# Order of the near-sum evict and scale steps inside the first head of stage_masks' Vector loop

A Trainium2 kernel in raw Bass, reviewed for correctness before it was run.

## The reference

~~~python
import numpy as np
import jax
import jax.numpy as jnp
def _softmax(x, axis=-1):
    return jax.nn.softmax(x, axis=axis)
def _gelu(x):
    return jax.nn.gelu(x, approximate=True)
def _silu(x):
    return jax.nn.silu(x)
def _sigmoid(x):
    return jax.nn.sigmoid(x)
def _layernorm(x, axis=-1, eps=1e-05):
    m = jnp.mean(x, axis=axis, keepdims=True)
    v = jnp.var(x, axis=axis, keepdims=True)
    return (x - m) / jnp.sqrt(v + eps)
def _scatter_add(tgt, idx, src, axis=0):
    return tgt.at[idx].add(src)
def _segment_sum(src, seg, n):
    return jax.ops.segment_sum(src, seg, n)
kernel_name = 'mk_adj_ffn_d1_adj_r2_6c1e4a'
def setup_inputs(seed: int=0):
    np.random.seed(seed)
    _w = jnp.asarray
    def _rec_inputs():
        import jax
        import jax.numpy as jnp
        _gk = jax.random.key(seed)
        x = -0.0002928 + 1 * jax.random.normal(jax.random.fold_in(_gk, 1), (2048, 512), jnp.float32)
        _a = jax.random.bernoulli(jax.random.fold_in(_gk, 2), 0.000976562, (2048, 2048))
        _af = _a.astype(jnp.float32)
        adj = _af
        return (x, adj)
    x, adj = _rec_inputs()
    def _L0_gnn_setup():
        import jax, jax.numpy as jnp
        import numpy as np
        N = 2048
        D_IN = 512
        H = 16
        DH = D_IN // H
        ALPHA = 0.2
        MASK_VAL = -65500.0
        key = jax.random.key(seed)
        ks = jax.random.split(key, 7)
        x = jax.random.normal(ks[0], (N, D_IN), dtype=jnp.float32)
        adj = jax.random.randint(ks[1], (N, N), 0, 2).astype(jnp.float32)
        s = 1.0 / np.sqrt(D_IN)
        W_seq = jax.random.normal(ks[2], (D_IN, D_IN), dtype=jnp.float32) * s
        a1 = jax.random.normal(ks[3], (DH,), dtype=jnp.float32) / np.sqrt(DH)
        a2 = jax.random.normal(ks[4], (DH,), dtype=jnp.float32) / np.sqrt(DH)
        W_out = jax.random.normal(ks[5], (D_IN, D_IN), dtype=jnp.float32) * s
        b_out = jax.random.normal(ks[6], (D_IN,), dtype=jnp.float32) * 0.01
        return {'x': x, 'adj': adj, 'W_seq': W_seq, 'a1': a1, 'a2': a2, 'W_out': W_out, 'b_out': b_out}
    _L0_gnn_all = _L0_gnn_setup()
    _L0_gnn_in = {k: v for k, v in _L0_gnn_all.items() if k in ('W_seq', 'a1', 'a2', 'W_out', 'b_out')}
    del _L0_gnn_all
    def _L0_ffn_setup():
        import jax, jax.numpy as jnp
        import numpy as np
        import math
        B, S, D = (2, 1024, 512)
        H = 16
        HD = D // H
        FFN = 1024
        E = 8
        TOP_K = 2
        CAP_FACTOR = 1.25
        EPS = 1e-06
        BASE = 10000.0
        CAP = max(math.ceil(B * S * TOP_K * CAP_FACTOR / E), 1)
        def _rmsnorm(x, w):
            rms = jax.lax.rsqrt(jnp.mean(x * x, axis=-1, keepdims=True) + EPS)
            return w * x * rms
        def _rope(x, cos, sin):
            xr = x[..., 0::2]
            xi = x[..., 1::2]
            c = cos[None, None]
            s_ = sin[None, None]
            out_r = xr * c - xi * s_
            out_i = xr * s_ + xi * c
            return jnp.stack([out_r, out_i], axis=-1).reshape(x.shape)
        def _mha(x, w_qkv, w_o):
            b, s, d = x.shape
            qkv = x @ w_qkv
            q, k, v = jnp.split(qkv, 3, axis=-1)
            to_heads = lambda z: z.reshape(b, s, H, HD).transpose(0, 2, 1, 3)
            q, k, v = (to_heads(q), to_heads(k), to_heads(v))
            theta = BASE ** (-2.0 * (jnp.arange(HD // 2, dtype=jnp.float32) / HD))
            freqs = jnp.arange(s, dtype=jnp.float32)[:, None] * theta[None, :]
            cos, sin = (jnp.cos(freqs), jnp.sin(freqs))
            q = _rope(q, cos, sin)
            k = _rope(k, cos, sin)
            scores = jnp.einsum('bhqd,bhkd->bhqk', q, k) / jnp.sqrt(jnp.float32(HD))
            causal = jnp.tril(jnp.ones((s, s), dtype=bool))
            scores = jnp.where(causal, scores, -jnp.inf)
            attn = jax.nn.softmax(scores, axis=-1)
            y = jnp.einsum('bhqk,bhkd->bhqd', attn, v)
            y = y.transpose(0, 2, 1, 3).reshape(b, s, d)
            return y @ w_o
        def _moe(x, w_router, w1, w2):
            b, s, d = x.shape
            t = b * s
            xf = x.reshape(t, d)
            logits = xf.astype(jnp.float32) @ w_router.astype(jnp.float32)
            probs = jax.nn.softmax(logits, axis=-1)
            g, eidx = jax.lax.top_k(probs, TOP_K)
            fg = g.reshape(t * TOP_K)
            fe = eidx.reshape(t * TOP_K)
            tok_of = jnp.arange(t * TOP_K) // TOP_K
            masked = jnp.where(fe[None, :] == jnp.arange(E)[:, None], fg[None, :], -jnp.inf)
            vals, idx = jax.lax.top_k(masked, CAP)
            valid = jnp.isfinite(vals)
            gates = jnp.where(valid, vals, 0.0)
            tok = tok_of[idx]
            xe = xf[tok]
            h = jax.nn.relu(jnp.einsum('ecd,edf->ecf', xe, w1))
            ye = jnp.einsum('ecf,efd->ecd', h, w2) * gates[..., None]
            y = jnp.zeros_like(xf).at[tok.reshape(-1)].add(ye.reshape(-1, d))
            return y.reshape(b, s, d)
        key = jax.random.key(seed)
        ks = jax.random.split(key, 6)
        sd = 0.02
        return {'x': jax.random.normal(ks[0], (B, S, D), jnp.float32), 'g1': jnp.ones((D,), jnp.float32), 'w_qkv': jax.random.normal(ks[1], (D, 3 * D), jnp.float32) * sd, 'w_o': jax.random.normal(ks[2], (D, D), jnp.float32) * sd, 'g2': jnp.ones((D,), jnp.float32), 'w_router': jax.random.normal(ks[3], (D, E), jnp.float32) * sd, 'w1': jax.random.normal(ks[4], (E, D, FFN), jnp.float32) * sd, 'w2': jax.random.normal(ks[5], (E, FFN, D), jnp.float32) * sd}
    _L0_ffn_all = _L0_ffn_setup()
    _L0_ffn_in = {k: v for k, v in _L0_ffn_all.items() if k in ('g1', 'w_qkv', 'w_o', 'g2', 'w_router', 'w1', 'w2')}
    del _L0_ffn_all
    return {'x': x, 'adj': adj, 'L0_gnn_W_seq': _L0_gnn_in['W_seq'], 'L0_gnn_a1': _L0_gnn_in['a1'], 'L0_gnn_a2': _L0_gnn_in['a2'], 'L0_gnn_W_out': _L0_gnn_in['W_out'], 'L0_gnn_b_out': _L0_gnn_in['b_out'], 'L0_ffn_g1': _L0_ffn_in['g1'], 'L0_ffn_w_qkv': _L0_ffn_in['w_qkv'], 'L0_ffn_w_o': _L0_ffn_in['w_o'], 'L0_ffn_g2': _L0_ffn_in['g2'], 'L0_ffn_w_router': _L0_ffn_in['w_router'], 'L0_ffn_w1': _L0_ffn_in['w1'], 'L0_ffn_w2': _L0_ffn_in['w2']}
def reference(x, adj, L0_gnn_W_seq, L0_gnn_a1, L0_gnn_a2, L0_gnn_W_out, L0_gnn_b_out, L0_ffn_g1, L0_ffn_w_qkv, L0_ffn_w_o, L0_ffn_g2, L0_ffn_w_router, L0_ffn_w1, L0_ffn_w2):
    import jax
    import jax.numpy as jnp
    def _L0_gnn_ref(x, adj, W_seq, a1, a2, W_out, b_out):
        import jax, jax.numpy as jnp
        import numpy as np
        N = 2048
        D_IN = 512
        H = 16
        DH = D_IN // H
        ALPHA = 0.2
        MASK_VAL = -65500.0
        seq = (x @ W_seq).reshape(N, H, DH)
        score1 = jnp.einsum('nhd,d->hn', seq, a1)
        score2 = jnp.einsum('nhd,d->hn', seq, a2)
        scores = score1[:, :, None] + score2[:, None, :]
        scores = jax.nn.leaky_relu(scores, negative_slope=ALPHA)
        scores = scores + (1.0 - adj)[None, :, :] * MASK_VAL
        attn = jax.nn.softmax(scores, axis=-1)
        hidden = jnp.einsum('hij,jhd->ihd', attn, seq).reshape(N, D_IN)
        hidden = hidden @ W_out + b_out
        return jax.nn.elu(hidden)
    def _L0_ffn_ref(x, g1, w_qkv, w_o, g2, w_router, w1, w2):
        import jax, jax.numpy as jnp
        import numpy as np
        import math
        B, S, D = (2, 1024, 512)
        H = 16
        HD = D // H
        FFN = 1024
        E = 8
        TOP_K = 2
        CAP_FACTOR = 1.25
        EPS = 1e-06
        BASE = 10000.0
        CAP = max(math.ceil(B * S * TOP_K * CAP_FACTOR / E), 1)
        def _rmsnorm(x, w):
            rms = jax.lax.rsqrt(jnp.mean(x * x, axis=-1, keepdims=True) + EPS)
            return w * x * rms
        def _rope(x, cos, sin):
            xr = x[..., 0::2]
            xi = x[..., 1::2]
            c = cos[None, None]
            s_ = sin[None, None]
            out_r = xr * c - xi * s_
            out_i = xr * s_ + xi * c
            return jnp.stack([out_r, out_i], axis=-1).reshape(x.shape)
        def _mha(x, w_qkv, w_o):
            b, s, d = x.shape
            qkv = x @ w_qkv
            q, k, v = jnp.split(qkv, 3, axis=-1)
            to_heads = lambda z: z.reshape(b, s, H, HD).transpose(0, 2, 1, 3)
            q, k, v = (to_heads(q), to_heads(k), to_heads(v))
            theta = BASE ** (-2.0 * (jnp.arange(HD // 2, dtype=jnp.float32) / HD))
            freqs = jnp.arange(s, dtype=jnp.float32)[:, None] * theta[None, :]
            cos, sin = (jnp.cos(freqs), jnp.sin(freqs))
            q = _rope(q, cos, sin)
            k = _rope(k, cos, sin)
            scores = jnp.einsum('bhqd,bhkd->bhqk', q, k) / jnp.sqrt(jnp.float32(HD))
            causal = jnp.tril(jnp.ones((s, s), dtype=bool))
            scores = jnp.where(causal, scores, -jnp.inf)
            attn = jax.nn.softmax(scores, axis=-1)
            y = jnp.einsum('bhqk,bhkd->bhqd', attn, v)
            y = y.transpose(0, 2, 1, 3).reshape(b, s, d)
            return y @ w_o
        def _moe(x, w_router, w1, w2):
            b, s, d = x.shape
            t = b * s
            xf = x.reshape(t, d)
            logits = xf.astype(jnp.float32) @ w_router.astype(jnp.float32)
            probs = jax.nn.softmax(logits, axis=-1)
            g, eidx = jax.lax.top_k(probs, TOP_K)
            fg = g.reshape(t * TOP_K)
            fe = eidx.reshape(t * TOP_K)
            tok_of = jnp.arange(t * TOP_K) // TOP_K
            masked = jnp.where(fe[None, :] == jnp.arange(E)[:, None], fg[None, :], -jnp.inf)
            vals, idx = jax.lax.top_k(masked, CAP)
            valid = jnp.isfinite(vals)
            gates = jnp.where(valid, vals, 0.0)
            tok = tok_of[idx]
            xe = xf[tok]
            h = jax.nn.relu(jnp.einsum('ecd,edf->ecf', xe, w1))
            ye = jnp.einsum('ecf,efd->ecd', h, w2) * gates[..., None]
            y = jnp.zeros_like(xf).at[tok.reshape(-1)].add(ye.reshape(-1, d))
            return y.reshape(b, s, d)
        x = x + _mha(_rmsnorm(x, g1), w_qkv, w_o)
        x = x + _moe(_rmsnorm(x, g2), w_router, w1, w2)
        return x
    x = x + _L0_gnn_ref(_layernorm(x, axis=-1), adj, L0_gnn_W_seq, L0_gnn_a1, L0_gnn_a2, L0_gnn_W_out, L0_gnn_b_out)
    x = x + _L0_ffn_ref(_layernorm(x, axis=-1)[None], L0_ffn_g1, L0_ffn_w_qkv, L0_ffn_w_o, L0_ffn_g2, L0_ffn_w_router, L0_ffn_w1, L0_ffn_w2)[0]
    return x
_drawn_inputs = setup_inputs
def setup_inputs(seed=0):
    import zlib
    import numpy as np
    out = dict(_drawn_inputs(seed))
    spreads = {'L0_ffn_g1': (1.0, 0.6), 'L0_ffn_g2': (1.0, 0.6)}
    factors = {'L0_gnn_b_out': 7.286,
     'L0_ffn_w_qkv': 7.635,
     'L0_ffn_w_o': 7.404,
     'L0_ffn_w_router': 8.0,
     'L0_ffn_w1': 8.0,
     'L0_ffn_w2': 8.0}
    for name, (base, spread) in spreads.items():
        noise = np.random.default_rng([zlib.crc32(name.encode()), seed]).standard_normal(out[name].shape)
        drawn = base * np.exp(spread * noise) if base else spread * noise
        out[name] = jnp.asarray(drawn.astype(out[name].dtype))
    for name, factor in factors.items():
        out[name] = (out[name] * factor).astype(out[name].dtype)
    return out
~~~

## The kernel before

This version deadlocked:

~~~text
DeadlockException: Deadlock detected!
simulate(): machine quiescent with 54 timeline(s) still parked — deadlock:
  core 0 I-1121: parked on SemWait { wait: SyncWait { sync_type: semaphore, id: 161, ant_name: Some("m_near_ready"), wait_mode: sem_ge_imm, wait_value: Some(4), wait_reg: None }, receive_overhead_ns: 0 }
  core 0 I-13916: parked on SemWait { wait: SyncWait { sync_type: semaphore, id: 96, ant_name: Some("barrier_Pool_Activation_PE_DVE_SP_gather"), wait_mode: sem_ge_imm, wait_value: Some(4), wait_reg: None }, receive_overhead_ns: 8 }
  core 0 I-1427: parked on SemWait { wait: SyncWait { sync_type: semaphore, id: 146, ant_name: Some("m_mask_ready"), wait_mode: sem_ge_imm, wait_value: Some(4), wait_reg: None }, receive_overhead_ns: 8 }
  core 0 I-1429: parked on DeviceAcquire { device: Engine { engine: Activation, component: WAIT_STAGE }, role: OTHER, parts: DeviceParts { mask: 65535, mode: 0 } }
  core 0 I-1431: parked on DeviceAcquire { device: Engine { engine: Activation, component: WAIT_STAGE }, role: OTHER, parts: DeviceParts { mask: 65535, mode: 0 } }
  core 0 I-1433: parked on DeviceAcquire { device: Engine { engine: Activation, component: WAIT_STAGE }, role: OTHER, parts: DeviceParts { mask: 65535, mode: 0 } }
  core 0 I-1435: parked on DeviceAcquire { device: Engine { engine: Activation, component: WAIT_STAGE }, role: OTHER, parts: DeviceParts { mask: 65535, mode: 0 } }
[cut]
~~~

Parts that the change does not touch are left out, as marked.

~~~python
from contextlib import ExitStack
import concourse.bass as bass
import numpy as np
from concourse import mybir
F32 = mybir.dt.float32
F32R = mybir.dt.float32r
BF16 = mybir.dt.bfloat16
I32 = mybir.dt.int32
U32 = mybir.dt.uint32
ALU = mybir.AluOpType
ACT = mybir.ActivationFunctionType
AX = mybir.AxisListType.X
ds = bass.ds
P = 128
N, D = 2048, 512
T = N // P
KD = D // P
H, DH = 16, 32
LN_EPS, RMS_EPS = 1e-5, 1e-6
ALPHA = 0.2
BANK = 512
class Stage:
# ... lines 23 to 29 left out
    def sb(self, name, shape, dt=F32):
        return self.ctx.enter_context(self.nc.sbuf_tensor(f"{self.name}_{name}", shape, dt))
    def ps(self, name, shape, dt=F32):
        return self.ctx.enter_context(self.nc.psum_tensor(f"{self.name}_{name}", shape, dt))
# ... lines 34 to 43 left out
def stage_sequence(nc, sem, keep, x, adj, w_seq, a1, a2):
    seq, adjT, s1, s2 = keep["seq"], keep["adjT"], keep["s1"], keep["s2"]
    with Stage(nc, "a") as st:
        X = keep["V"]
        xT = st.sb("xT", [P, KD, N])
        W = st.sb("w", [P, KD, D])
# ... lines 50 to 191 left out
BIG = float(2 ** 64)
def stage_factors(nc, sem, keep, uac_dram):
    s1, s2, ident = keep["s1"], keep["s2"], keep["ident"]
    fB, fD, bias, Dp = (keep[n] for n in ("B", "D", "bias", "Dp"))
    with Stage(nc, "f") as st:
# ... lines 197 to 200 left out
        M = st.sb("M", [P, H])
# ... lines 202 to 250 left out
                pe.transpose(p0[0:H, 0:P], pm[:, :], ident[:, :]).then_inc(pmT, 1)
                pe.wait_ge(link, 1)
                pe.wait_ge(dg_ready, 1)
                pe.matmul(p1[:, 0:H], ones[:, :], dg[:, :], start=True, stop=True).then_inc(M_full, 1)
                flat = uac[:, :, :, :].rearrange("p n h t -> p (n h t)")
                for n in range(6):
                    if n == 0:
                        pe.wait_ge(u_ready, 1)
                    if n == 2:
                        pe.wait_ge(exp_done, 1)
                    mm = pe.transpose(p2[:, n * P:(n + 1) * P], flat[:, n * P:(n + 1) * P], ident[:, :])
                mm.then_inc(turned, 1)
            @block.sync
            def _(sp):
                sp.wait_ge(rows_ready, 2)
                sp.dma_start(uac_dram.rearrange("n h (t q) -> (n h t) q", t=T).rearrange("(c r) q -> r c q", c=6),
                             rows[:, :, :]).then_inc(rows_out, 16)
                sp.wait_ge(rows_out, 16)
SPLITS = 3
TILE = 32
RELUS, MASKS = 2, 3
def stage_masks(nc, sem, keep, uac_dram, near_dram):
    seq, adjT, hT = keep["seq"], keep["adjT"], keep["hT"]
    fB, fD, bias, Dp = (keep[n] for n in ("B", "D", "bias", "Dp"))
    C = 2 * DH + 2
    with Stage(nc, "m") as st:
        ub = [st.sb(f"ub{i}", [P, N]) for i in range(2)]
        step = [st.sb(f"step{i}", [P, N], BF16) for i in range(RELUS)]
        mask = [st.sb(f"mask{i}", [P, N], BF16) for i in range(MASKS)]
        work = st.sb("work", [P, T * C])
        R = work[:, :].rearrange("p (t c) -> p t c", t=T)
        U = work[:, 0:2 * BANK].rearrange("p (n i) -> p n i", n=2)
        S = [st.sb(f"S{i}", [P, T, SPLITS, C], BF16) for i in range(2)]
        neg = [st.sb(f"neg{i}", [P, T, SPLITS, DH], BF16) for i in range(2)]
        den = [st.sb(f"den{i}", [P, T, TILE], BF16) for i in range(2)]
        scale, dscale, near = st.sb("scale", [P, 2, BANK]), st.sb("dscale", [P, BANK]), st.sb("near", [P, BANK])
        dsum = st.sb("dsum", [P, BANK])
        pick, pick3 = st.sb("pick", [P, 4, TILE]), st.sb("pick3", [SPLITS * H, H])
        rec = dsum
        idle = S[1][0:SPLITS * H, :, :, :].rearrange("p t s c -> p (t s c)")
        gd = [idle[:, 2 * BANK * i:2 * BANK * (i + 1)].bitcast(F32) for i in range(2)]
        crow = ub[1]
        bd = [st.ps(f"bd{i}", [P, 2 * BANK]) for i in range(2)]
        dn = [st.ps(f"dn{i}", [P, BANK]) for i in range(2)]
        db, spare = st.ps("db", [P, BANK]), st.ps("spare", [P, BANK])
        setup, link = sem("m_setup"), sem("m_link")
        u_in = [sem(f"m_u_in{i}") for i in range(2)]
        s_ready = [sem(f"m_s_ready{i}") for i in range(2)]
        step_ready, mask_ready, mask_free = (sem("m_" + n) for n in ("step", "mask_ready", "mask_free"))
        full = [sem(f"m_full{i}") for i in range(2)]
        taken = [sem(f"m_taken{i}") for i in range(2)]
        scale_in, dsum_ready, db_full, h_ready, h_sent = (
            sem("m_" + n) for n in ("scale_in", "dsum", "db", "h_ready", "h_sent"))
        crow_in, near_full, gd_ready, near_sum, near_ready, near_out = (
            sem("m_" + n) for n in ("crow_in", "near_full", "gd", "near_sum", "near_ready", "near_out"))
        gbank = [bd[1][:, 0:BANK], bd[1][:, BANK:2 * BANK], dn[1][:, :], spare[:, :]]
        GR = SPLITS * H
        SCALES = 16 * (2 * 5 + 1)
        with nc.Block() as block:
            @block.gpsimd
            def _(pool):
                pool.memset(pick[:, :, :], 1.0).then_inc(setup, 1)
                pool.memset(pick3[:, :], 0.0).then_inc(setup, 1)
                pool.memset(dscale[:, :], 0.0).then_inc(setup, 1)
                for r in range(2):
                    pool.memset(den[r][:, :, :], 0.0).then_inc(setup, 1)
                pool.wait_ge(setup, 5)
                pool.affine_select(out=pick[:, :, :], in_=pick[:, :, :], compare_op=ALU.is_ge, fill=0.0, base=0,
                                   pattern=[[-TILE, 4], [0, TILE]], channel_multiplier=1).then_inc(setup, 1)
                for s in range(SPLITS):
                    pool.affine_select(out=pick3[:, :], in_=pick3[:, :], compare_op=ALU.not_equal, fill=1.0,
                                       base=-H * s, pattern=[[-1, H]], channel_multiplier=1).then_inc(setup, 1)
                    pool.wait_ge(setup, 7 + s)
                pool.affine_select(out=pick[:, :, :], in_=pick[:, :, :], compare_op=ALU.is_ge, fill=0.0, base=5,
                                   pattern=[[TILE, 4], [0, TILE]], channel_multiplier=-1).then_inc(setup, 1)
            @block.sync
            def _(sp):
                def row(n, h):
                    return uac_dram[n, h:h + 1, :]
                def load_u(h):
                    if h >= 2:
                        sp.wait_ge(step_ready, (h - 1) * T)
                    if h == 1:
                        sp.wait_ge(near_sum, 4)
                    sp.dma_start(ub[h % 2][:, :], row(0, h).to_broadcast([P, N])).then_inc(u_in[h % 2], 16)
                def load_scales(h):
                    if h >= 1:
                        sp.wait_ge(h_ready, h)
                    else:
                        sp.wait_ge(setup, 10)
                    for n in range(2):
                        chunks = uac_dram[1 + n, h, :].rearrange("(c i) -> c i", c=4)
                        sp.dma_start(scale[:, n, :], chunks[:, None, :].to_broadcast([4, TILE, BANK])).then_inc(scale_in, 16)
                        for c in range(4):
                            q = TILE * c + SPLITS * n
                            sp.dma_start(dscale[q:q + SPLITS, :],
                                         chunks[c:c + 1, :].to_broadcast([SPLITS, BANK])).then_inc(scale_in, 16)
                    if h == 0:
                        sp.wait_ge(near_ready, 4)
                        sp.dma_start(near_dram, crow[0:H, :]).then_inc(near_out, 16)
                        sp.wait_ge(near_out, 16)
                    chunks = near_dram[h, :].rearrange("(c i) -> c i", c=4)
                    sp.dma_start(near[:, :], chunks[:, None, :].to_broadcast([4, TILE, BANK])).then_inc(scale_in, 16)
                def store(h):
                    sp.wait_ge(h_ready, h + 1)
                    for c in range(4):
                        sp.dma_start(hT[TILE * (h % 4):TILE * (h % 4 + 1), h // 4, c * BANK:(c + 1) * BANK],
                                     U[c * TILE:(c + 1) * TILE, 0, :]).then_inc(h_sent, 16)
                load_u(0)
                sp.dma_start(crow[0:H, :], uac_dram[2, :, :]).then_inc(crow_in, 16)
                load_scales(0)
                load_u(1)
                for h in range(H):
                    if h >= 1:
                        store(h - 1)
                        load_scales(h)
                    if h + 2 < H:
                        load_u(h + 2)
                store(H - 1)
                sp.wait_ge(h_sent, 64 * H)
            @block.scalar
            def _(act):
                for h in range(H):
                    act.wait_ge(u_in[h % 2], 16 * (h // 2) + 16)
                    for j in range(T):
                        n = h * T + j
                        if n >= RELUS:
                            act.wait_ge(mask_ready, n - RELUS + 1)
                        act.activation(step[n % RELUS][:, :], ub[h % 2][:, :], ACT.Relu, bias=bias[:, j, h:h + 1],
                                       scale=BIG).then_inc(step_ready, 1)
            @block.vector
            def _(dve):
                lk = Link(dve, link)
                def weigh(h):
                    sh = seq[:, :, h * DH:(h + 1) * DH]
                    for z, f in enumerate((fB, fD)):
                        col = f[:, :, h:h + 1]
                        dve.tensor_tensor(R[:, :, z * DH:(z + 1) * DH], sh, col.to_broadcast([P, T, DH]), ALU.mult)
                        last = dve.tensor_copy(R[:, :, 2 * DH + z:2 * DH + z + 1], col)
                    lk(last)
                def high(h, n):
                    lk(dve.tensor_copy(S[h % 2][:, :, n, :], R[:, :, :]))
                def remainder(h, n):
                    lk(dve.tensor_tensor(R[:, :, :], R[:, :, :], S[h % 2][:, :, n, :], ALU.subtract))
                def lowest(h):
                    lk(dve.tensor_tensor(S[h % 2][:, :, 2, :], R[:, :, :], S[h % 2][:, :, 1, :], ALU.subtract))
                def negate(h):
                    r = h % 2
                    dve.tensor_scalar(neg[r][:, :, :, :], S[r][:, :, :, DH:2 * DH], -1.0, None, ALU.mult)
                    dve.tensor_copy(den[r][:, :, 0:SPLITS], S[r][:, :, :, 2 * DH])
                    dve.tensor_scalar(den[r][:, :, SPLITS:2 * SPLITS], S[r][:, :, :, 2 * DH + 1], -1.0, None,
                                      ALU.mult).then_inc(s_ready[r], 1)
                def prepare(h, part):
                    if part == 0:
                        if h >= 2:
                            dve.wait_ge(h_sent, 64 * (h - 1))
                        weigh(h)
                        if h >= 2:
                            dve.wait_ge(full[h % 2], h // 2)
                        high(h, 0)
                    elif part == 1:
                        remainder(h, 0)
                        high(h, 1)
                    elif part == 2:
                        lowest(h)
                        negate(h)
                def take(h):
                    dve.wait_ge(full[h % 2], h // 2 + 1)
                    dve.wait_ge(scale_in, SCALES * (h + 1))
                    dve.tensor_tensor(dsum[:, :], dn[h % 2][:, :], dscale[:, :], ALU.mult).then_inc(dsum_ready, 1)
                    lk(dve.tensor_tensor(U[:, :, :], bd[h % 2][:, :].rearrange("p (n i) -> p n i", n=2),
                                         scale[:, :, :], ALU.mult))
                    dve.sem_inc(taken[h % 2], 1)
                    lk(dve.tensor_tensor(U[:, 0, :], U[:, 0, :], U[:, 1, :], ALU.add))
                def divide(h):
                    dve.wait_ge(db_full, h + 1)
                    lk(dve.tensor_tensor(rec[:, :], db[:, :], near[:, :], ALU.add))
                    lk(dve.reciprocal(rec[:, :], rec[:, :]))
                    dve.tensor_tensor(U[:, 0, :], U[:, 0, :], rec[:, :], ALU.mult).then_inc(h_ready, 1)
                def near_evict(c):
                    dve.wait_ge(near_full, c + 1)
                    dve.tensor_copy(gd[c % 2], gbank[c][0:GR, :]).then_inc(gd_ready, 1)
                def near_scale(c):
                    if c == 0:
                        dve.wait_ge(crow_in, 16)
                    dve.wait_ge(near_sum, c + 1)
                    cut = slice(c * BANK, (c + 1) * BANK)
                    dve.tensor_tensor(crow[0:H, cut], crow[0:H, cut], gbank[c][0:H, :], ALU.mult).then_inc(near_ready, 1)
                def mask_of(h, j):
                    n = h * T + j
                    dve.wait_ge(step_ready, n + 1)
                    if n >= MASKS:
                        dve.wait_ge(mask_free, n - MASKS + 1)
                    dve.tensor_tensor(mask[n % MASKS][:, :], step[n % RELUS][:, :], adjT[:, j, :],
                                      ALU.min).then_inc(mask_ready, 1)
                dve.wait_ge(setup, 10)
                for part in range(3):
                    prepare(0, part)
                for h in range(H):
                    for j in range(T):
                        if h == 0 and j in (1, 2):
                            near_evict(j - 1)
                        if h == 0 and j in (3, 4):
                            near_scale(j - 3)
                            near_evict(j - 1)
                        if h == 0 and j in (5, 6):
                            near_scale(j - 3)
                        if h >= 1 and j == 3:
                            take(h - 1)
                        if h >= 1 and j == 6:
                            divide(h - 1)
                        if h + 1 < H and j in (9, 11, 13):
                            prepare(h + 1, (j - 9) // 2)
                        mask_of(h, j)
                take(H - 1)
                divide(H - 1)
            @block.tensor
            def _(pe):
                def near_product(c):
                    for j in range(T):
                        mm = pe.matmul(gbank[c][0:GR, :], Dp[:, j, :, :].rearrange("p s h -> p (s h)"),
                                       adjT[:, j, c * BANK:(c + 1) * BANK], start=(j == 0), stop=(j == T - 1))
                    mm.then_inc(near_full, 1)
                def near_total(c):
                    pe.wait_ge(gd_ready, c + 1)
                    pe.matmul(gbank[c][0:H, :], pick3[:, :], gd[c % 2], start=True, stop=True).then_inc(near_sum, 1)
                def spread(out, lhs, rhs, c, **flags):
                    return pe.matmul(out[c * TILE:(c + 1) * TILE, :], lhs, rhs[:, c * BANK:(c + 1) * BANK], **flags)
                def total(h):
                    pe.wait_ge(dsum_ready, h + 1)
                    pe.matmul(db[:, :], pick[:, :, :].rearrange("p c d -> p (c d)"), dsum[:, :],
                              start=True, stop=True).then_inc(db_full, 1)
                pe.wait_ge(setup, 10)
                for c in range(4):
                    near_product(c)
                for c in range(4):
                    near_total(c)
                for h in range(H):
                    r = h % 2
                    pe.wait_ge(s_ready[r], h // 2 + 1)
                    if h >= 2:
                        pe.wait_ge(taken[r], h // 2)
                    if h == 1:
                        pe.wait_ge(near_ready, 4)
                    up, down = bd[r][:, 0:BANK], bd[r][:, BANK:2 * BANK]
                    for j in range(T):
                        n = h * T + j
                        first, last = j == 0, j == T - 1
                        for s in range(SPLITS):
                            for c in range(4):
                                spread(down, S[r][:, j, s, DH:2 * DH], adjT[:, j, :], c,
                                       start=(first and s == 0), stop=False)
                        pe.wait_ge(mask_ready, n + 1)
                        moving = mask[n % MASKS]
                        for s in range(SPLITS):
                            for c in range(4):
                                spread(up, S[r][:, j, s, 0:DH], moving, c,
                                       start=(first and s == 0), stop=(last and s == 2))
                        for s in range(SPLITS):
                            for c in range(4):
                                spread(down, neg[r][:, j, s, :], moving, c, start=False, stop=(last and s == 2))
                        for c in range(4):
                            mm = spread(dn[r], den[r][:, j, :], moving, c, start=first, stop=last)
                        mm.then_inc(mask_free, 1)
                        if h >= 1 and j == 5:
                            total(h - 1)
                    pe.wait_ge(mask_free, (h + 1) * T)
                    pe.sem_inc(full[r], 1)
                total(H - 1)
def stage_gnn_output(nc, sem, keep, x, w_out, b_out, g1, xe_dram):
    hT, X1, xgT, mv, rstd, ident = (keep[n] for n in ("hT", "X1", "xgT", "mv", "rstd", "ident"))
    with Stage(nc, "o") as st:
        W = st.sb("w", [P, KD, D])
        brow, grow = st.sb("brow", [P, D]), st.sb("grow", [P, D])
        Y = st.sb("y", [P, T, D])
        v = [st.sb(f"v{i}", [P, D]) for i in range(2)]
        low = [st.sb(f"low{i}", [P, D]) for i in range(2)]
        square = st.sb("square", [P, D])
        zeros = st.sb("zeros", [P, 4 * D])
        zeroed, cleared = sem("o_zeroed"), sem("o_cleared")
        stats = st.sb("stats", [P, T, 6])
        ve, sd, ms, rms = (st.sb(n, [P, T]) for n in ("ve", "sd", "ms", "rms"))
        ps_t = [st.ps(f"t{i}", [P, BANK]) for i in range(2)]
        ps_s = [st.ps(f"s{i}", [P, BANK]) for i in range(2)]
        x_in = [sem(f"o_x_in{i}") for i in range(4)]
        w_in, row_in = sem("o_w_in"), sem("o_row_in")
        link, full, low_ready, exp_ready, x1_ready = (sem("o_" + n) for n in ("link", "full", "low", "exp", "x1"))
        ve_ready, sd_ready, y_ready, ms_ready, xg_ready, t_full, t_ready = (
            sem("o_" + n) for n in ("ve", "sd", "y", "ms", "xg", "tf", "tr"))
        with nc.Block() as block:
            @block.sync
            def _(sp):
                sp.dma_start(W[:, :, :], w_out.rearrange("(k p) n -> p k n", p=P)).then_inc(w_in, 16)
                sp.dma_start(brow[:, :], b_out.partition_broadcast(P)).then_inc(row_in, 16)
                sp.dma_start(grow[:, :], g1.partition_broadcast(P)).then_inc(row_in, 16)
                xv = x.rearrange("(t p) d -> p t d", p=P)
                for c in range(4):
                    sp.dma_start(X1[:, 4 * c:4 * c + 4, :], xv[:, 4 * c:4 * c + 4, :]).then_inc(x_in[c], 16)
            @block.gpsimd
            def _(pool):
                pool.memset(zeros[:, :], 0.0).then_inc(zeroed, 1)
                pool.wait_ge(zeroed, 1)
                for c in range(EXPERTS * CAP // (4 * P)):
                    pool.dma_start(xe_dram[c * 4 * P:(c + 1) * 4 * P, :].rearrange("(p r) d -> p (r d)", r=4),
                                   zeros[:, :]).then_inc(cleared, 16)
                pool.wait_ge(cleared, 16 * (EXPERTS * CAP // (4 * P)))
            @block.scalar
            def _(act):
                for t in range(T):
                    act.wait_ge(low_ready, t + 1)
                    act.activation(low[t % 2][:, :], low[t % 2][:, :], ACT.Exp).then_inc(exp_ready, 1)
                act.wait_ge(ve_ready, 1)
                act.activation(sd[:, :], ve[:, :], ACT.Sqrt).then_inc(sd_ready, 1)
                for t in range(T):
                    act.wait_ge(y_ready, t + 1)
                    if t >= 1:
                        act.wait_ge(ms_ready, t)
                    act.activation(square[:, :], Y[:, t, :], ACT.Square, accum_out=ms[:, t:t + 1]).then_inc(ms_ready, 1)
                act.wait_ge(ve_ready, 2)
                act.activation(sd[:, :], ve[:, :], ACT.Sqrt).then_inc(sd_ready, 1)
                for t in range(T):
                    act.wait_ge(t_full, t + 1)
                    act.activation(xgT[:, :, t * P:(t + 1) * P],
                                   ps_t[t % 2][:, :].rearrange("p (k q) -> p k q", q=P), ACT.Copy).then_inc(t_ready, 1)
            @block.vector
            def _(dve):
                lk = Link(dve, link)
                dve.wait_ge(row_in, 32)
                def residual(t):
                    dve.wait_ge(exp_ready, t + 1)
                    if t % 4 == 0:
                        dve.wait_ge(x_in[t // 4], 16)
                    lk(dve.scalar_tensor_tensor(v[t % 2][:, :], v[t % 2][:, :], 0.0, low[t % 2][:, :], ALU.max, ALU.add))
                    lk(dve.scalar_tensor_tensor(X1[:, t, :], v[t % 2][:, :], -1.0, X1[:, t, :], ALU.add, ALU.add))
                    dve.bn_stats(stats[:, t, :], X1[:, t, :]).then_inc(x1_ready, 1)
                for t in range(T):
                    dve.wait_ge(full, t + 1)
                    lk(dve.tensor_tensor(v[t % 2][:, :], ps_s[t % 2][:, :], brow[:, :], ALU.add))
                    dve.tensor_scalar(low[t % 2][:, :], v[t % 2][:, :], 0.0, None, ALU.min).then_inc(low_ready, 1)
                    if t >= 1:
                        residual(t - 1)
                residual(T - 1)
                dve.wait_ge(x1_ready, T)
                for t in range(T):
                    last = dve.bn_aggr(mv[:, t, :], stats[:, t, :])
                lk(last)
                lk(dve.tensor_scalar(ve[:, :], mv[:, :, 1], LN_EPS, None, ALU.add))
                dve.sem_inc(ve_ready, 1)
                dve.wait_ge(sd_ready, 1)
                root_of_inverse(dve, lk, rstd, sd, ve)
                for t in range(T):
                    dve.tensor_scalar(Y[:, t, :], X1[:, t, :], mv[:, t, 0:1], rstd[:, t:t + 1],
                                      ALU.subtract, ALU.mult).then_inc(y_ready, 1)
                dve.wait_ge(ms_ready, T)
                lk(dve.tensor_scalar(ve[:, :], ms[:, :], 1.0 / D, RMS_EPS, ALU.mult, ALU.add))
                dve.sem_inc(ve_ready, 1)
                dve.wait_ge(sd_ready, 2)
                root_of_inverse(dve, lk, rms, sd, ve)
                for t in range(T):
                    dve.scalar_tensor_tensor(Y[:, t, :], Y[:, t, :], rms[:, t:t + 1], grow[:, :],
                                             ALU.mult, ALU.mult).then_inc(xg_ready, 1)
            @block.tensor
            def _(pe):
                def product(t):
                    if t == 0:
                        pe.wait_ge(w_in, 16)
                    if t >= 2:
                        pe.wait_ge(low_ready, t - 1)
                    for k in range(KD):
                        mm = pe.matmul(ps_s[t % 2][:, :], hT[:, k, t * P:(t + 1) * P], W[:, k, :],
                                       start=(k == 0), stop=(k == KD - 1))
                    mm.then_inc(full, 1)
                for t in range(T):
                    product(t)
                for t in range(T):
                    pe.wait_ge(xg_ready, t + 1)
                    if t >= 2:
                        pe.wait_ge(t_ready, t - 1)
                    for k in range(KD):
                        mm = pe.transpose(ps_t[t % 2][:, k * P:(k + 1) * P], Y[:, t, k * P:(k + 1) * P], ident[:, :])
                    mm.then_inc(t_full, 1)
EXPERTS, FFN, TOP, CAP = 8, 1024, 2, 640
ROWS = 3 * DH
NC = N // BANK
def stage_qkv(nc, sem, keep, w_qkv, cos, sin, parts_dram):
    xgT, V = keep["xgT"], keep["V"]
    with Stage(nc, "q") as st:
        W = st.sb("w", [P, KD, 3 * D])
        C, S = st.sb("cos", [P, N]), st.sb("sin", [P, N])
        raw = [st.sb(f"raw{i}", [P, BANK]) for i in range(2)]
        swap = [st.sb(f"swap{i}", [P, BANK]) for i in range(2)]
        turn = [st.sb(f"turn{i}", [P, BANK]) for i in range(2)]
        hi = [st.sb(f"hi{i}", [P, BANK], F32R) for i in range(2)]
        lo = [st.sb(f"lo{i}", [P, BANK], F32R) for i in range(2)]
        ps = [st.ps(f"p{i}", [P, BANK]) for i in range(4)]
        w_in = [sem(f"q_w_in{i}") for i in range(3)]
        t_in = sem("q_t_in")
        link, full, v_done, raw_ready, cos_done, parts_ready = (
            sem("q_" + n) for n in ("link", "full", "v", "raw", "cosd", "parts"))
        sent = [sem(f"q_sent{i}") for i in range(2)]
        jobs = [(m, g, c) for m in range(2) for g in range(KD) for c in range(NC)]
        with nc.Block() as block:
            @block.sync
            def _(sp):
                wv = w_qkv.rearrange("(k p) n -> p k n", p=P)
                for m in (2, 0, 1):
                    sp.dma_start(W[:, :, m * D:(m + 1) * D], wv[:, :, m * D:(m + 1) * D]).then_inc(w_in[m], 16)
# ... lines 658 to 723 left out
def stage_attention(nc, sem, keep, parts_dram, o_dram):
    V, ident, ident_b = keep["V"], keep["ident"], keep["ident_b"]
    SCALE = float(DH) ** -0.5
    BIG = -1e30
    STEPS = []
# ... lines 729 to 731 left out
    NS = len(STEPS)
    END = {c: max(s for s in range(NS) if STEPS[s][0] == c) for c in range(NC)}
    PIECES = [(hh, t, ch, BANK if ch < t // 4 else (t % 4 + 1) * P)
              for hh in range(2) for t in range(T) for ch in range(t // 4 + 1)]
    NP = len(PIECES)
    FROM, TO = 3, 16
# ... lines 738 to 740 left out
    GAPS = 4
    K1 = ROWS + 1
    OUT = DH + 1
    with Stage(nc, "t") as st:
        Q = [[st.sb(f"Q{r}{hh}", [P, N], F32R) for hh in range(2)] for r in range(2)]
        K = [[st.sb(f"K{r}{hh}", [P, N], F32R) for hh in range(2)] for r in range(2)]
        v = [st.sb(f"v{r}", [P, T, 2, DH]) for r in range(2)]
        E = [[st.sb(f"E{s}{hh}", [P, 2, BANK]) for hh in range(2)] for s in range(2)]
# ... lines 749 to 767 left out
        LAST = H // 4 - 1
        with nc.Block() as block:
# ... lines 770 to 895 left out
            def _(pe):
# ... lines 897 to 911 left out
                def scores(j, r, s, hh):
                    c, kt, off, w = STEPS[s]
                    base = j * (2 * NS) + r * NS
                    if s == 0 and hh == 0:
                        pe.wait_ge(m_in[r], j * 32 + 32)
                    pe.wait_ge(exp_done[hh], base + s + 1)
                    q0 = c * BANK + off
                    diag = kt >= 4 * c
                    for b in range(2):
                        o = b * BANK
                        mm = pe.matmul(ps_s[hh][:, o:o + w], K[r][hh][0:K1, (kt + b) * P:(kt + b + 1) * P],
                                       Q[r][hh][0:K1, q0:q0 + w], start=True, stop=not diag)
                        if diag and b == 0:
                            mm = pe.matmul(ps_s[hh][:, o:o + P], ident_b[:, :], trik[:, P:2 * P], start=False, stop=True)
                        if diag and b == 1:
                            mm = pe.matmul(ps_s[hh][:, o:o + 2 * P], ident_b[:, :], trik[:, :], start=False, stop=True)
                    mm.then_inc(s_full[hh], 1)
# ... lines 929 to 944 left out
                def main(j, r, following):
                    p = 0
                    for s in range(NS):
# ... lines 948 to 952 left out
                        for gap in range(GAPS):
# ... lines 954 to 959 left out
                            for _ in range((n + gap) // GAPS):
                                piece(*following, p)
                                p += 1
                        if following is not None and s == TO:
                            maxima(*following)
                    pe.wait_ge(pv_done, j * (2 * NS) + r * NS + NS + 2)
# ... lines 966 to 1113 left out
FAR = 1 << 20
def stage_slots(nc, sem, keep, xe_dram):
    Z, prob, gate, place = (keep[n] for n in ("Z", "prob", "gate", "place"))
    E = EXPERTS
    with Stage(nc, "s") as st:
# ... lines 1119 to 1136 left out
        BITS = list(range(29, -1, -1))
# ... lines 1138 to 1229 left out
FK = FFN // P
ST = CAP // P
HC = CAP // 2
def stage_experts(nc, sem, keep, w1, w2, xe_dram, ye_dram):
    ident = keep["ident"]
    with Stage(nc, "e") as st:
# ... lines 1236 to 1252 left out
        PARTS = ((0, 0), (0, 1), (1, 0))
        HN = 2 * FK
# ... lines 1255 to 1412 left out
def stage_combine(nc, sem, keep, res_dram, ye_dram, out):
    gate, place = keep["gate"], keep["place"]
    R = 4
# ... lines 1416 to 1453 left out
def constants():
# ... lines 1455 to 1459 left out
    return {"cos": np.tile(cos, (4, 1)), "sin": np.tile(sin, (4, 1))}
def program(nc, ins, outs, scratch, upto=99):
    sems = {}
    ctx = ExitStack()
    with ctx:
        def sem(name):
            if name not in sems:
                sems[name] = nc.alloc_semaphore(name=name)
# ... lines 1468 to 1508 left out
SCRATCH = {"uac": ((3, H, N), F32), "near": ((H, N), F32), "parts": ((4, D, N), F32), "o": ((H * (DH + 1), N), F32), "rec": ((H, N), F32), "res": ((N, D), F32),
           "xe": ((EXPERTS * CAP, D), F32), "ye": ((EXPERTS * CAP, D), F32)}
NAMES = ["x", "adj", "L0_gnn_W_seq", "L0_gnn_a1", "L0_gnn_a2", "L0_gnn_W_out", "L0_gnn_b_out", "L0_ffn_g1",
         "L0_ffn_w_qkv", "L0_ffn_w_o", "L0_ffn_g2", "L0_ffn_w_router", "L0_ffn_w1", "L0_ffn_w2"]
def kernel(**inputs):
# ... lines 1514 to 1518 left out
    ins = {n: nc.dram_tensor(f"in_{n}", a.shape, mybir.dt.from_np(a.dtype), kind="ExternalInput").ap()
           for n, a in arrays.items()}
    out = nc.dram_tensor("out", (N, D), F32, kind="ExternalOutput").ap()
    scratch = {n: nc.dram_tensor(f"scratch_{n}", shape, dt).ap() for n, (shape, dt) in SCRATCH.items()}
# ... lines 1523 to 1526 left out
~~~

## The change

The change reschedules the four-chunk "near" denominator work that the Vector engine interleaves with the masks of head 0. All four evictions and the first two scalings now sit before the third mask, and the last two scalings come before the fifth. The Tensor engine can therefore finish its four `near_total` products before the Vector engine first needs a mask buffer back. The two-slot `gd` staging and the in-place scaling of `crow` are kept.

~~~diff
--- before.py
+++ after.py
@@ -447,15 +447,17 @@
                 for part in range(3):
                     prepare(0, part)
                 for h in range(H):
                     for j in range(T):
-                        if h == 0 and j in (1, 2):
-                            near_evict(j - 1)
-                        if h == 0 and j in (3, 4):
-                            near_scale(j - 3)
-                            near_evict(j - 1)
-                        if h == 0 and j in (5, 6):
-                            near_scale(j - 3)
+                        if h == 0 and j == 2:
+                            near_evict(0)
+                            near_evict(1)
+                            for c in range(2):
+                                near_scale(c)
+                                near_evict(c + 2)
+                        if h == 0 and j == 4:
+                            near_scale(2)
+                            near_scale(3)
                         if h >= 1 and j == 3:
                             take(h - 1)
                         if h >= 1 and j == 6:
                             divide(h - 1)
~~~

## The check

The check is the build for the chip, then a run in the instruction-level simulator with its race detector on. The run must end, and the outputs must be finite and agree with the reference within bounds. The ways it can end:

A. it passes
B. a data race: two accesses to the same memory (SBUF, PSUM or DRAM) that nothing orders, a PSUM bank conflict among them
C. a semaphore race: a wait that different increments can meet, or an increment or clear that is not ordered with a wait and can change what the wait sees
D. deadlock or hang: instructions wait on each other for ever, whether the build finds the cycle, the simulator stops, or the run times out
E. NaN or inf turns up in an output or on the way
F. wrong values: finite, but they differ from the reference by more than the check allows
G. a read of memory that was never written or still holds another tile's data, or an access out of bounds
H. the build refuses the kernel: no space, an operand or instruction that the hardware rules do not allow, or a check of the builder such as low-precision accumulation
I. the chip stops the program with an error

## The review, before the run

**The old cycle.** `mask_of(0, 3)` waits for `mask_free` to reach 3 - 3 + 1 = 1. The Tensor engine gives that only after all four `near_total` calls. `near_total(3)` needs `gd_ready` 4, which came from `near_evict(3)` at j = 4, behind mask 3. The parked waits (`m_mask_ready` >= 4 and `m_near_ready` >= 4) match this.

**The new order.** Masks 0 and 1 need no `mask_free`. At j = 2 the Vector engine runs evict 0, evict 1, scale 0, evict 2, scale 1, evict 3.
- Evicts 0 and 1 need `near_full` 1 and 2, from products that wait only on `setup`.
- Scales 0 and 1 need `near_sum` 1 and 2, which follow `gd_ready` 1 and 2.
- After evict 3, `gd_ready` is 4 and the Tensor engine enters head 0. `s_ready[0]` was raised before the loop.
- Mask 2 needs no buffer back, and mask 3 gets `mask_free` 1.
- Scales 2 and 3 at j = 4 wait for `near_sum` 3 and 4, which depend on nothing later. `near_ready` then reaches 4.

**`gd` reuse.** Evict 2 overwrites `gd[0]` after scale 0 waited for `near_sum` 1, so `near_total(0)` has read it. Evict 3 is protected the same way by `near_sum` 2. `gd` lies in `S[1]`, which `prepare(1, 0)` first writes at j = 9, after the wait for `near_sum` 4. The extent is 2 × 1024 of 3168 bf16 columns.

**`crow` in `ub[1]`.** It is loaded under `crow_in`, scaled under `near_ready` and stored under `near_out`. `load_u(1)` is issued after `sp.wait_ge(near_out, 16)`, so its overwrite is ordered.

**PSUM.** `bd` takes 4 banks, `dn` 2, `db` 1 and `spare` 1, which makes 8. Head 0 writes `bd[0]` and `dn[0]`; the near banks are `bd[1]`, `dn[1]` and `spare`. Head 1 waits for `near_ready` 4. `near_total(c)` overwrites its bank only after `gd_ready` c + 1. Each `spread` targets its own 32-partition quadrant, so its `start` does not clear a neighbour's accumulation bits.

**Later heads.**
- `SCALES` is 176, and 11 DMAs of 16 match it. The next set waits for `h_ready`.
- `take(h-1)` at j = 3, `total` after the Tensor engine's j = 5, and `divide` at j = 6 form no cycle.
- `full`, `taken` and `s_ready` count h//2 per parity correctly.
- `step` and `mask` rotate by 2 and 3, with matching waits.
- `load_u(h)` waits for `step_ready` (h-1)·16, the last read of that buffer.

**Least trusted place: the tail.** `U` shares `work` with `R`. The read of `U` by `store(h-1)` is normally closed by `dve.wait_ge(h_sent, 64 * (h - 1))` in the following `prepare`. There is no `prepare(16)`. `take(15)` therefore rewrites `U` with no direct wait on `store(14)`, that is, on `h_sent` 960.

What remains is its wait for `scale_in` 2816. Those DMAs are issued on the same SP queue after `store(14)`. The Trainium skill's DMA page says a later completion implies earlier reads have finished only within one queue of one DMA engine. The scale loads have an outer dimension of 4 and so use fewer engines than the 32-partition stores.

In time the store starts near j = 6 of head 15 and the write comes after j = 15, so the values should be right. A detector that gives DMAs of one queue no order would report it. The change does not touch this code, and the earlier run never got that far.

**Numerics and build.** The reordering changes no arithmetic. `pick3` sums the three splits, and `pick` sums rows 32c to 32c+5 of `dsum`. The denominator is `db + near`, as the branch split requires. The previous version built with these same instructions. The later stages are only partly visible.

Chances: A 0.56, B 0.28, C 0.03, D 0.04, E 0.01, F 0.05, G 0.01, H 0.01, I 0.01.

Forecast: A

## The result

The version failed with a data race.

~~~text
RaceCondition: Single-core race (core 0)
WRITE(m_work) without proper synchronization with prior op READ(m_work) that updates m_h_sent to 912, but this WRITE only waited on m_h_sent >= 896. The prior op is SDMA packets on HWDGE queue of SP (qSPDynamicHW) engines 0,1,2,3,4,5,6,7,8,9,10,11,12,13,14,15 (#263 on engine 0).
Prior Instruction I-1393 :  SP DMACopy wait:S[m_h_ready]>=15 out=[dt.float32@k_rows_set+530432:[[8192, 32], [1, 512]]] in=[dt.float32@m_work_set:[[1056, 32], [1, 512]]] queue=qSPDynamicHW mode=Copy oob_is_err=True cce_op=AluOpType.bypass single_packet=False ant_dge_precooked=False  update:S[m_h_sent]+=16
Current Instruction I-3225 : DVE TensorTensor out=[dt.float32@m_work_set:[[1056, 128], [1, 1024]]] in=[dt.float32@m_bd1_set:[[1024, 128], [1, 1024]], dt.float32@m_scale_set:[[1024, 128], [1, 1024]]] op=AluOpType.mult  update:S[m_link]++1
~~~

## The repair

A later version passed the same check. Against the failing version:

~~~diff
--- before.py
+++ after.py
@@ -411,18 +411,20 @@
                     elif part == 1:
                         remainder(h, 0)
                         high(h, 1)
                     elif part == 2:
                         lowest(h)
                         negate(h)
                 def take(h):
                     dve.wait_ge(full[h % 2], h // 2 + 1)
                     dve.wait_ge(scale_in, SCALES * (h + 1))
+                    if h >= 1:
+                        dve.wait_ge(h_sent, 64 * h)
                     dve.tensor_tensor(dsum[:, :], dn[h % 2][:, :], dscale[:, :], ALU.mult).then_inc(dsum_ready, 1)
                     lk(dve.tensor_tensor(U[:, :, :], bd[h % 2][:, :].rearrange("p (n i) -> p n i", n=2),
                                          scale[:, :, :], ALU.mult))
                     dve.sem_inc(taken[h % 2], 1)
                     lk(dve.tensor_tensor(U[:, 0, :], U[:, 0, :], U[:, 1, :], ALU.add))
                 def divide(h):
                     dve.wait_ge(db_full, h + 1)
                     lk(dve.tensor_tensor(rec[:, :], db[:, :], near[:, :], ALU.add))
                     lk(dve.reciprocal(rec[:, :], rec[:, :]))
~~~

## Why

The fault is a missing wait in front of the last rewrite of `work`. `U` is a view of `work` (`U = work[:, 0:2 * BANK]...`). `store(h)` sends `U[..., 0, :]` to `hT` with four DMAs, each adding 16 to `h_sent`. The next writer of `U` must therefore wait until those reads are done.

The Vector engine has only one wait on `h_sent` in the failing version. It stands in `prepare`: `dve.wait_ge(h_sent, 64 * (h - 1))`. `prepare(h + 1)` is called in head h, at j = 9, 11 and 13, and only under `h + 1 < H`.

For heads up to 14, that wait also covers the later `take`. `take(h)` needs `store(0)` to `store(h - 1)` finished, which is `h_sent` 64·h. `prepare(h + 1)` has already waited for exactly 64·h.

The last head breaks the pattern.
- `prepare(15)` runs in head 14 and waits for 64 · 14 = 896, so stores 0 to 13 are done.
- In head 15, `take(14)` runs at j = 3. `divide(14)` runs at j = 6 and brings `h_ready` to 15.
- The SP queue then issues `store(14)`, whose four DMAs take `h_sent` to 912, 928, 944 and 960.
- No `prepare(16)` exists. After the loop, `take(H - 1)` writes `U` with 896 as the last value of `h_sent` that the Vector engine has waited for.

The message agrees with every number. The earlier operation waits for `S[m_h_ready]>=15`, reads 32 partitions of `m_work` and takes `h_sent` to 912: it is the c = 0 DMA of `store(14)`. The current instruction multiplies `m_bd1` by `m_scale` into `m_work` over 128 partitions by 1024. That is the `U` product in `take(15)`, since 15 % 2 = 1. The message says it waited only for 896.

The one remaining link is `dve.wait_ge(scale_in, SCALES * (h + 1))`, for 2816 in `take(15)`. The last scale and near loads were issued on the same SP queue after `store(14)`. The checker did not accept that as order. The run does not settle whether it never credits order within a queue or found these loads on too few engines.

The printed change did not introduce the fault. `prepare`, `take` and `store` are identical before and after it. The earlier version stopped in head 0, with a wait for `m_mask_ready` at 4 parked. The reordering of the near steps removed that deadlock, so the run reached the tail.

The repair adds `if h >= 1: dve.wait_ge(h_sent, 64 * h)` to `take`. For h = 15 it waits for 960, which needs all four DMAs of `store(14)`. The count is exact: `store(15)` cannot have added to it, because it waits for `h_ready` 16, which `divide(15)` raises later. For h = 1 to 14 the wait repeats what `prepare(h + 1)` already enforced, and the `if` only skips a wait for 0. No cycle arises, since `store(14)` waits for `divide(14)`, earlier in Vector order, and the SP instructions ahead of it need nothing from `take(15)`.

The wait is a real ordering of the write behind the reads, so it cures the fault. It is the whole of the repair, and the later version passed. No run shows whether the failing version would have given wrong values.

## On a chip

The order is missing on a chip too: if the write overtook the DMAs, parts of `hT` could hold head 15's values in place of head 14's result. The Trainium skill's page on DMA bandwidth and descriptors says that nothing orders DMAs across the 16 engines, and its rule for the engine count puts the last scale loads on at most 4 engines while the message shows the store on all 16, so `scale_in` does not cover the store. By the code, most of head 15 lies between store and write, so actual damage looks unlikely; no chip run is shown.

## The review in hindsight

The review found the exact place. It wrote that "`take(15)` therefore rewrites `U` with no direct wait on `store(14)`, that is, on `h_sent` 960", and it saw that the scale loads "use fewer engines than the 32-partition stores". It then put B at 0.28 and forecast A.

What went wrong is the weight given to "the write comes after j = 15, so the values should be right", a statement that no run refutes. Elapsed time was set against a check whose race detector asks what orders two accesses. The review's own engine comparison had already shown that `scale_in` proves nothing about the store's other engines, so no ordering was left to lean on. "A detector that gives DMAs of one queue no order would report it" left open a question that, by the skill page's rules, this comparison had closed against the kernel: even with order granted within each engine's queue, the loads do not reach every engine of the store.

Two lines, read with that engine comparison, pointed to B before any run: the only Vector wait on `h_sent`, and its guard `if h + 1 < H`. The remark that the earlier run never got that far was right, and it removed any comfort from the earlier run.

The trace of the near steps and the closing of the head 0 deadlock were correct; the run got through to the tail.

## What to carry to other kernels

When one step's wait protects a buffer for another step, check the last trip, where the step that carries the wait may be skipped. Write down the semaphore value the last writer needs and the highest value its engine has waited for; here they were 960 and 896. A later DMA on the same queue does not stand in for the earlier one's completion semaphore when it runs on fewer engines. After a deadlock is repaired, code beyond the old stopping point has not yet been run, so review it as new.
